# A change to a kernel

A Trainium2 kernel in raw Bass. Each change is traced through the code before it is run; then its result is given, and at the end why.

## The inputs

The reference program's inputs, by name, type and shape:

~~~text
x: float32 [3125, 128]
src: int32 [100000]
dst: int32 [100000]
edge_attr_16: float32 [100000, 16]
edge_attr_6: float32 [100000, 6]
L0_gnn_W: float32 [128, 128]
L0_gnn_a: float32 [4, 80]
L1_gnn_W_neigh: float32 [128, 128]
L1_gnn_b_neigh: float32 [128]
L1_gnn_W_self: float32 [128, 128]
L1_gnn_b_self: float32 [128]
L2_gnn_Wg: float32 [128, 128]
L2_gnn_Ws: float32 [128, 128]
L2_gnn_bg: float32 [128]
L2_gnn_W1: float32 [128, 512]
L2_gnn_b1: float32 [512]
L2_gnn_W2: float32 [512, 512]
L2_gnn_b2: float32 [512]
L2_gnn_W3: float32 [512, 128]
L2_gnn_b3: float32 [128]
L3_gnn_W: float32 [128, 128]
L3_gnn_b: float32 [128]
L3_gnn_We: float32 [6, 128]
L3_gnn_be: float32 [128]
~~~

## The kernel

This version passes the check below. Parts that the changes do not touch are left out, as marked.

~~~python
import concourse.bass as bass
from concourse import mybir
from contextlib import ExitStack
FP32 = mybir.dt.float32
BF16 = mybir.dt.bfloat16
FP16 = mybir.dt.float16
I32 = mybir.dt.int32
ALU = mybir.AluOpType
ACT = mybir.ActivationFunctionType
AX = mybir.AxisListType.X
ds = bass.ds
N = 3125
E = 100000
F = 128
# ... lines 15 to 18 left out
TS = 96
NT = -(-N // TS)
LAST = N - TS * (NT - 1)
NPAD = NT * TS
EP, EC = 125, 800
# ... lines 24 to 36 stand in the diff
E6C = 3 * EF3
OCOL = TS + E6C
HCOL = 64
FAR = 20000.0
# ... lines 41 to 47 left out
class Steps:
    def __init__(self, eng, sem):
        self.eng, self.sem, self.n, self.at = eng, sem, 0, 0
    def done(self, ins):
        ins.then_inc(self.sem, 1)
        self.n += 1
    def wait(self):
        self.eng.wait_ge(self.sem, self.at + self.n)
    def __call__(self, ins):
        self.done(ins)
        self.wait()
def gnn_stack(nc, x, src, dst, ea16, ea6, W0, a0, Wn, bn, Wsf, bs, Wg, Ws, bg, W1, b1, W2, b2, W3, b3, W4, b4, We, be, out):
    ctx = ExitStack()
    with ctx:
        def sb(name, shape, dt=FP32):
            return ctx.enter_context(nc.sbuf_tensor(name, shape, dt))
        def sem(name):
            return ctx.enter_context(nc.semaphore(name))
# ... lines 66 to 68 left out
        records = dram("records", [CH * NC, W])
        counts = dram("counts", [NT, TS, DW], FP16)
        arenaA = sb("arenaA", [128, NC * W])
        arenaB = sb("arenaB", [128, EC * W])
        arenaC = sb("arenaC", [128, 6 * EC + 500])
        ident = sb("ident", [128, 128])
        identb = sb("identb", [128, 128], BF16)
        ones = sb("ones", [128, 128])
# ... lines 77 to 85 stand in the diff
        xT, esum = arenaD[:, 0:NPAD], arenaD[:, NPAD:2 * NPAD]
        w0s = sb("w0s", [F, F])
        w0T = sb("w0T", [F, F])
        ablk = sb("ablk", [F, 2 * HEADS])
        edgeblk = sb("edgeblk", [128, 8 * HEADS])
        wcat = sb("wcat", [F, F + 2 * HEADS])
        wnT = sb("wnT", [F, F])
        wsT = sb("wsT", [F, F])
        wgs = sb("wgs", [F, 2, F])
        w4s = sb("w4s", [F, F])
        wext = sb("wext", [128, F])
        brow1 = sb("brow1", [2, F])
        brow3 = sb("brow3", [1, F])
# ... lines 99 to 107 stand in the diff
        smalls = sb("smalls", [128, 2, 48])
        ea16s = arenaA[0:EP, 0:EC * EF0]
        rec = arenaB[0:EP, :].rearrange("p (c w) -> p c w", w=W)
# ... lines 111 to 118 stand in the diff
        HE = EC // 2 * EF3
        ysflat = ys[:, :, :].rearrange("p t f -> p (t f)")
        e6h = [ysflat[0:EP, 0:HE], esum[0:EP, 0:HE]]
# ... lines 122 to 138 stand in the diff
        zerow = arenaC[:, 6 * EC - BANK:6 * EC]
        lut = arenaD[0:TS, 2 * NPAD - NC * 6:2 * NPAD].bitcast(BF16).rearrange("p (c h) -> p c h", h=12)
        o = 0
        stat = arenaC[:, o:o + UN * GR * 64].bitcast(BF16).rearrange("p (s f) -> p s f", f=128); o += UN * GR * 64
        statf = arenaC[:, o:o + UN * GR * TS].rearrange("p (s f) -> p s f", f=TS); o += UN * GR * TS
# ... lines 144 to 158 left out
        BW = BT * TS
# ... lines 160 to 163 left out
        acc = [ctx.enter_context(nc.psum_tensor(f"acc{b}", [128, BANK], FP32)) for b in range(8)]
        psT = acc[7][0:TS, 0:256].bitcast(BF16).rearrange("p (j e) -> p j e", j=GR)
        psS = acc[7][:, 256:256 + GR * HEADS * 3]
        ld_ends, ld_x, ld_e16, ld_e6, ld_w, ld_w2, ld_w3 = (
            sem(n) for n in ("ld_ends", "ld_x", "ld_e16", "ld_e6", "ld_w", "ld_w2", "ld_w3"))
        pool_step, pool_passed, consts, sent_done, e6_split = (sem(n) for n in ("pool_step", "pool_passed", "consts", "sent_done", "e6_split"))
        prep_in, prep_out = sem("prep_in"), sem("prep_out")
# ... lines 171 to 185 stand in the diff
        xh_ready, halves_ready, xT_in, xT_ready = (sem(n) for n in ("xh_ready", "halves_ready", "xT_in", "xT_ready"))
        tile_used, neigh_out, deg_in, deg_out = (sem(n) for n in ("tile_used", "neigh_out", "deg_in", "deg_out"))
        blk_ready, blk_used, out_done = sem("blk_ready"), sem("blk_used"), sem("out_done")
        mlp_in, mlp_out = sem("mlp_in"), sem("mlp_out")
        TURNS = NG // UN
        block = ctx.enter_context(nc.Block())
        @block.sync
        def _(sp):
            for lo, hi in ((0, 112), (112, EP)):
                sp.dma_start(srci[lo:hi, :], src.rearrange("(p c) -> p c", p=EP)[lo:hi, :]).then_inc(ld_ends, 16)
                sp.dma_start(dsti[lo:hi, :], dst.rearrange("(p c) -> p c", p=EP)[lo:hi, :]).then_inc(ld_ends, 16)
            sp.wait_ge(consts, 1)
            sp.dma_start(xs[0:TS, 0:NT - 1, :], x[0:TS * (NT - 1), :].rearrange("(t p) f -> p t f", p=TS)).then_inc(ld_x, 16)
            sp.dma_start(xs[0:LAST, NT - 1, :], x[TS * (NT - 1):N, :]).then_inc(ld_x, 16)
            sp.dma_start(w0s[:, :], W0).then_inc(ld_w, 16)
# ... lines 201 to 204 left out
            for j in range(8):
                sp.dma_start(edgeblk[EF0 * j:EF0 * j + EF0, HEADS * j:HEADS * j + HEADS],
                             a0[:, 2 * HF:2 * HF + EF0].rearrange("h d -> d h"), allow_slow_non_contiguous=True).then_inc(ld_w, 16)
            for lo, hi in ((0, 112), (112, EP)):
                sp.dma_start(ea16s[lo:hi, :], ea16.rearrange("(p c) d -> p (c d)", p=EP)[lo:hi, :]).then_inc(ld_e16, 16)
# ... lines 210 to 218 stand in the diff
                            (brow1[1:2, :], bs.rearrange("(a f) -> a f", a=1)),
                            (brow3[0:1, :], b3.rearrange("(a f) -> a f", a=1)),
                            (bcol[:, 0:1], bg.rearrange("(p a) -> p a", a=1)),
# ... lines 222 to 227 left out
                sp.dma_start(to, frm, allow_slow_non_contiguous=True).then_inc(ld_w2, 16)
            for k in range(TP):
                sp.wait_ge(piece_ready, k + 1)
                sp.dma_start(table[k * TT * TS:(k + 1) * TT * TS, :].rearrange("(t p) f -> p t f", p=TS),
                             tpiece).then_inc(piece_done, 16)
# ... lines 233 to 245 stand in the diff
                sp.dma_start(to, frm).then_inc(ld_w3, 16)
            for lay in range(3):
                if lay:
                    sp.wait_ge(tile_used, NT * lay)
                sp.dma_start(ring0, counts[0, :, :]).then_inc(count_in[AR], 16)
                for s in range(AR):
                    sp.dma_start(ring[:, s, :], counts[1 + s, :, :]).then_inc(count_in[s], 16)
                with sp.Fori(1, (NT - 1) // AR) as i:
                    for s in range(AR):
                        sp.wait_ge(tile_used, i * AR + (NT * lay + 2 + s - AR))
                        sp.dma_start(ring[:, s, :],
                                     counts[ds(i * AR + (1 + s), 1), :, :].rearrange("t p d -> p (t d)")).then_inc(count_in[s], 16)
            sp.wait_ge(x_ready, 4)
            sp.dma_start(out[0:TS * (NT - 1), :].rearrange("(t p) f -> p t f", p=TS), xs[0:TS, 0:NT - 1, :]).then_inc(out_done, 16)
            sp.dma_start(out[TS * (NT - 1):N, :], xs[0:LAST, NT - 1, :]).then_inc(out_done, 16)
            sp.wait_ge(out_done, 32)
        @block.gpsimd
        def _(pool):
# ... lines 264 to 270 left out
            nc.gpsimd.memset(zerob[:, :], 0.0).then_inc(consts, 1)
            step.done(nc.gpsimd.memset(ones[:, :], 1.0))
            step.done(nc.gpsimd.memset(ident[:, :], 0.0))
            step.done(nc.gpsimd.memset(degsel[:, :], 0.0))
            step(nc.gpsimd.memset(tril[:, :], 1.0))
            step.done(nc.gpsimd.affine_select(out=tril[:, :], in_=tril[:, :], compare_op=ALU.is_gt, fill=0.0,
# ... lines 277 to 288 stand in the diff
            pool.sem_inc(consts, 1)
            pool.wait_ge(ld_e6, 64)
            for k in range(2):
                e = e6h[k].rearrange("p (c d) -> p c d", d=EF3)
                to = recb[:, k * (EC // 2):(k + 1) * (EC // 2), :]
                for part in range(3):
                    at = 2 * R_E6 + EF3 * part
# ... lines 296 to 311 stand in the diff
                    pool.sem_inc(pool_passed, 1)
                    for s in range(HALF):
# ... lines 314 to 325 stand in the diff
                c0 = i * SLOTS + k * GR
                step(nc.gpsimd.tensor_copy(
                    rowid[:, k * GR:(k + 1) * GR],
                    recs[:, ds(c0, GR), R_DST:R_DST + 1].rearrange("p c w -> p (c w)").bitcast(I32)))
                pool.sem_inc(pool_passed, 1)
# ... lines 331 to 336 left out
            with pool.Fori(1, TURNS) as i:
                step.at = i * UN - UN
                for k in range(UN):
                    pool.wait_ge(msg_ready, i * UN + (k + 1 - UN))
                    gather(i, k)
        @block.tensor
        def _(pe):
            pe.wait_ge(consts, 2)
            pe.wait_ge(ld_w, 16 * (1 + 2 * HEADS + 8))
            nc.tensor.transpose(acc[0][:, 0:F], w0s[:, :], ident[:, :]).then_inc(prep_in, 1)
# ... lines 347 to 349 left out
            nc.tensor.transpose(acc[2][:, 0:F], wnT[:, :], ident[:, :]).then_inc(prep_in, 1)
            nc.tensor.transpose(acc[3][:, 0:F], wsT[:, :], ident[:, :]).then_inc(prep_in, 1)
            pe.wait_ge(prep_out, 4)
            pe.wait_ge(ld_x, 32)
            def turn_x(q, first):
                if q == 8:
                    pe.wait_ge(xT_ready, first + 1)
# ... lines 357 to 362 left out
            for t in range(NT):
                if t >= 4:
                    pe.wait_ge(prep_out, 4 + t - 3)
# ... lines 366 to 373 stand in the diff
                    last = nc.tensor.transpose(acc[5][:, k * EP:(k + 1) * EP], ein[:, k * 128:(k + 1) * 128], ident[0:EP, 0:EP])
                last.then_inc(eT_in, 1)
                pe.wait_ge(eT_out, i + 1)
                for k in range(4):
                    last = nc.tensor.matmul(acc[6][0:EP, k * 32:(k + 1) * 32], eT[:, k * EP:(k + 1) * EP], edgeblk[:, :],
# ... lines 379 to 382 left out
            pe.wait_ge(lut_in, 1)
# ... lines 384 to 386 left out
            last.then_inc(lut_pe, 1)
            pe.wait_ge(lut_act, 1)
            for k in range(24):
                if k >= 4:
                    pe.wait_ge(lut_act, k - 2)
                nc.tensor.matmul(acc[k % 4][0:TS, 0:NC // 2], s3T[:, k // 2, :], inTile[:, (k % 2) * (NC // 2):(k % 2 + 1) * (NC // 2)],
                                 start=True, stop=True).then_inc(lut_pe, 1)
            pe.wait_ge(lut_act, 25)
            pe.wait_ge(el_out, EC // 32)
            pe.wait_ge(prep_out, 4 + NT)
            pe.wait_ge(offs_read, 1)
            pe.wait_ge(zero_ready, 1)
            for b in range(7):
                last = nc.tensor.matmul(acc[b][:, :], zerob[:, :], zerow[:, :].bitcast(BF16)[:, 0:BANK], start=True, stop=False, skip_group_check=True)
            def turn_stat(i, k):
                pe.wait_ge(stat_ready, i * UN + k + 1)
                if not (isinstance(i, int) and i * UN + k == 0):
                    pe.wait_ge(looked, i * UN + k)
                for j in range(GR):
                    last = nc.tensor.transpose(psT[:, j, :], stat[:, (k % UN) * GR + j, 0:TS], identb[:, :])
                last.then_inc(turned, 1)
            def look_up(i, k):
                pe.wait_ge(dT_ready, i * UN + k + 1)
                for j in range(GR):
                    c = (i * UN + k) * GR + j
# ... lines 412 to 439 stand in the diff
            turn(0)
            with pe.Fori(1, TURNS - 1) as i:
                turn(i)
            turn(TURNS - 1, last=True)
            for lay in range(3):
# ... lines 445 to 458 left out
                def count_tile(k, tile, start):
                    for h, half in enumerate((xh, xl)):
                        for b, (at, n) in enumerate(DB):
                            last = nc.tensor.matmul(acc[b][:, 0:n], half[:, ds(k, 1), :].rearrange("p t f -> p (t f)"),
                                                    tile[:, at:at + n], start=start and h == 0, stop=False,
                                                    skip_group_check=True)
# ... lines 465 to 472 left out
                for q in range(NB):
                    tiles = range(q * BT, min(NT, q * BT + BT))
                    n = len(tiles) * TS
                    cols = slice(q * BW, q * BW + n)
                    if lay == 1:
                        at = 9 * q
# ... lines 479 to 515 left out
        def _(act):
# ... lines 517 to 524 left out
            def copy_xT(first):
                for q in range(NB):
                    n = min(NPAD - q * BW, BW)
                    act.wait_ge(xT_in, first + q + 1)
                    nc.scalar.copy(xT[:, q * BW:q * BW + n], acc[q % 8][:, 0:n]).then_inc(xT_ready, 1)
            copy_xT(0)
            for t in range(NT):
# ... lines 532 to 537 left out
                nc.scalar.copy(ssrc[:, t, :], acc[t % 4][0:TS, TW:TW + HEADS]).then_inc(prep_out, 1)
            act.wait_ge(ld_e16, 32)
            def edge_logits(i):
                nc.scalar.copy(ein[:, :], ea16s[:, ds(i * 512, 512)]).then_inc(ein_ready, 1)
                act.wait_ge(eT_in, i + 1)
                nc.scalar.copy(eT[:, :], acc[5][:, 0:4 * EP]).then_inc(eT_out, 1)
                act.wait_ge(el_in, i + 1)
                nc.scalar.copy(rec[:, ds(i * 32, 32), R_EA:R_EA + HEADS],
                               acc[6][0:EP, 0:128].rearrange("p (c h) -> p c h", h=HEADS)).then_inc(el_out, 1)
# ... lines 547 to 551 left out
            def copy_stat(i, k):
                act.wait_ge(turned, i * UN + k + 1)
                s = (k % UN) * GR
                nc.scalar.copy(dT[:, s:s + GR, :], psT[:, :, :]).then_inc(dT_ready, 1)
# ... lines 556 to 584 stand in the diff
                        copy_stat(i, k + 2)
# ... lines 586 to 606 stand in the diff
            turn(0)
            with act.Fori(1, TURNS - 1) as i:
                turn(i)
            turn(TURNS - 1, last=True)
            act.wait_ge(main_done, NC)
# ... lines 612 to 616 left out
            for lay in range(4):
# ... lines 618 to 625 left out
                if lay != 1:
                    act.wait_ge(tile_used, NT * (lay + 1))
                    for b, (at, n) in enumerate(DB):
                        nc.scalar.mul(neT[:, at:at + n], acc[b][:, 0:n], 1.0 / XS).then_inc(neigh_out, 1)
                else:
                    for q in range(NB):
                        n = min(NPAD - q * BW, BW)
                        at = 9 * q
                        act.wait_ge(mlp_in, at + 1)
                        nc.scalar.activation(h0[:, 0:n], acc[7][:, 0:n], ACT.Relu, bias=bcol[:, 0:1]).then_inc(mlp_out, 1)
                        for m in range(KH):
                            act.wait_ge(mlp_in, at + 2 + m)
                            nc.scalar.activation(h1[:, m, 0:n], acc[m][:, 0:n], ACT.Tanh, bias=bcol[:, 1 + m:2 + m]).then_inc(mlp_out, 1)
                        for m in range(KH):
                            act.wait_ge(mlp_in, at + 6 + m)
                            nc.scalar.activation(h2[:, m, 0:n], acc[4 + m][:, 0:n], ACT.Tanh, bias=bcol[:, 1 + KH + m:2 + KH + m]).then_inc(mlp_out, 1)
        @block.vector
        def _(dve):
            step = Steps(dve, dve_step)
# ... lines 645 to 687 stand in the diff
                if part < 2:
                    step(V.tensor_tensor(ssrc[:, :, :], ssrc[:, :, :], s3[:, :, :, part], ALU.subtract))
            step(V.memset(mf[0:1, 0, :], 0.0))
# ... lines 691 to 713 stand in the diff
            dve.wait_ge(maps_ready, 1)
            dve.wait_ge(consts, 3)
            dve.wait_ge(recs_in, 16)
            V.memset(zerow[:, :], 0.0).then_inc(zero_ready, 1)
            def stat_group(i, k):
# ... lines 719 to 728 stand in the diff
                z = smalls[:, k % 2, 0:16]
                z3 = z.rearrange("p (j h) -> p j h", h=HEADS)
                dve.wait_ge(src_logits, i * UN + k + 1)
                V.tensor_reduce(z, psS[:, :].rearrange("p (a b) -> p a b", b=3), AX, ALU.add).then_inc(looked, 1)
# ... lines 733 to 741 left out
                V.tensor_tensor(z3, z3, m.rearrange("p (j a) -> p j a", a=1).to_broadcast([128, GR, HEADS]), ALU.subtract).then_inc(shifted, 1)
            def messages(i, k):
# ... lines 744 to 751 left out
                if not (isinstance(i, int) and i * UN + k < 2):
                    dve.wait_ge(main_done, (i * UN + k) * GR - GR)
# ... lines 754 to 757 left out
            def one_hot(i, k, j):
                c = (i * UN + k) * GR + j
                if not (isinstance(i, int) and c < GR):
                    dve.wait_ge(main_done, c - (GR - 1))
                V.tensor_scalar(hot[j], iotad[:, :], recs[:, ds(c, 1), R_DC:R_DC + 1].rearrange("p c w -> p (c w)"),
                                None, ALU.is_equal).then_inc(hot_ready, 1)
# ... lines 764 to 781 left out
            before = step.n
            with dve.Fori(1, TURNS - 1) as i:
                step.at = i * PER_TURN - PER_TURN
                turn(i)
                assert step.n == before + PER_TURN
# ... lines 787 to 793 stand in the diff
            V.tensor_scalar(scr, yr, 0.0, None, ALU.min).then_inc(elu_in, 1)
            dve.wait_ge(elu_in, 1)
            step(V.scalar_tensor_tensor(yr, yr, 0.0, xr, ALU.max, ALU.add))
            dve.wait_ge(elu_exp, 1)
            step(V.scalar_tensor_tensor(yr, scr, -1.0, yr, ALU.add, ALU.add))
            def wide(v):
                return v.rearrange("p (t a) -> p t a", a=1).to_broadcast([TS, NT, F])
            def norm():
# ... lines 802 to 806 left out
                V.tensor_scalar(st[0:TS, 0, :], st[0:TS, 0, :], 1.0 / F, EPS, ALU.mult, ALU.add).then_inc(root_in, 1)
            for lay in range(4):
# ... lines 809 to 811 left out
                V.tensor_tensor(xr, xr, wide(st[0:TS, 2, :]), ALU.mult).then_inc(x_ready, 1)
# ... lines 813 to 816 left out
                V.scalar_tensor_tensor(xl, xr, XS, xh, ALU.mult, ALU.subtract).then_inc(halves_ready, 1)
# ... lines 818 to 858 left out
~~~

## The check

Each version is built for the chip and then run in the instruction-level simulator with its race detector on. The run must end, and the outputs must be finite and agree with the reference within bounds. A version can fail by a data race, a semaphore race, a deadlock, NaN or inf, wrong values, a read of memory that it has not written, or a refusal by the build. The simulator fills memory that was never written with NaN and refuses most reads of bytes that still belong to an earlier tile.

## Change 1, to the kernel above

~~~diff
--- before.py
+++ after.py
@@ -24,13 +24,17 @@
 CH = 128
 GR = 4
 UN = 4
-NC = -(-(E // CH + NT) // (GR * UN)) * GR * UN
+NBIN = 2 * NT
+NC = -(-(E // CH + NBIN) // (GR * UN)) * GR * UN
 NG = NC // GR
 SLOTS = GR * UN
 BANK = 512
 DW = 3136
 DB = [(b * BANK, min(BANK, DW - b * BANK)) for b in range(-(-DW // BANK))]
-CEN = 1562
+HB = 3
+LOW = HB * BANK
+HW_ = DW - LOW
+BLOCKS = [64, 96, 160, 240, 240]
 W = 16
 R_DST, R_DC, R_SL, R_EA, R_E6 = 0, 1, 2, 3, 7
 TW = F + HEADS
@@ -77,9 +81,9 @@
         zerob = sb("zerob", [128, 128], BF16)
         tril = sb("tril", [128, 128])
         degsel = sb("degsel", [128, F])
-        iotad = sb("iotad", [128, DW], FP16)
+        iotad = sb("iotad", [128, HW_], FP16)
         iotas = sb("iotas", [128, TS], BF16)
-        binid = sb("binid", [128, NT])
+        binid = sb("binid", [128, NBIN])
         xs = sb("xs", [128, NT, F])
         ys = sb("ys", [128, NT, F])
         arenaD = sb("arenaD", [128, 2 * NPAD])
@@ -99,9 +103,10 @@
         bcol = sb("bcol", [F, 1 + 2 * KH])
         ssrc = sb("ssrc", [TS, NT, HEADS])
         s3 = sb("s3", [TS, NT, HEADS, 3], BF16)
-        bins = sb("bins", [128, 8, NT])
-        binsi = sb("binsi", [128, NT], I32)
-        tmap = sb("tmap", [1, 3, NC + 1], I32)
+        bins = sb("bins", [128, 6, NBIN])
+        carry = sb("carry", [EP, NBIN])
+        binsi = sb("binsi", [128, NBIN], I32)
+        tmap = sb("tmap", [1, 2, NC + 1], I32)
         st = sb("st", [128, 3, NT])
         places = sb("places", [EP, 2, SLOTS], I32)
         rowid = sb("rowid", [128, SLOTS], I32)
@@ -111,8 +116,14 @@
         recb = arenaB[0:EP, :].bitcast(BF16).rearrange("p (c w) -> p c w", w=2 * W)
         parts = [arenaC[0:EP, k * EC:(k + 1) * EC] for k in range(6)]
         srci, dsti = parts[0].bitcast(I32), parts[1].bitcast(I32)
-        mask, cum, srcf, tidf, pos, zero = parts
-        posi, parti = parts[5].bitcast(I32), parts[1].bitcast(I32)
+        srcf, half, tidf, work, pos = parts[0], parts[1], parts[2], parts[3], parts[4]
+        posi = parts[5].bitcast(I32)
+        MB = max(BLOCKS)
+        binb = parts[0][:, 0:EC // 2].bitcast(BF16)
+        masks = [parts[0][:, EC // 2 + k * MB // 2:EC // 2 + (k + 1) * MB // 2] for k in range(2)]
+        cums = [parts[1][:, k * MB:(k + 1) * MB] for k in range(2)]
+        zero = parts[2][:, 0:MB]
+        whole = [parts[2][:, (k + 1) * MB:(k + 2) * MB].bitcast(I32) for k in range(2)]
         eT = arenaC[:, 6 * EC:6 * EC + 4 * EP]
         ein = xT[0:EP, 0:512]
         batch = xT[0:EP, 512:512 + 2 * SLOTS * W].rearrange("p (h s w) -> p h s w", h=2, s=SLOTS)
@@ -122,17 +133,20 @@
         TP = 3
         TT = NT // TP
         tpiece = ysflat[0:TS, HE:HE + TT * TW].rearrange("p (t w) -> p t w", w=TW)
-        SP_ = 24
-        sent = esum[:, HE:HE + NC // SP_ * W].rearrange("p (c w) -> p c w", w=W)
+        SC = (NPAD - HE) // W
+        PADS = -(-NC // SC)
+        sent = esum[:, HE:HE + SC * W].rearrange("p (c w) -> p c w", w=W)
         mf = arenaC[0:NT, 0:3 * (NC + 1)].rearrange("p (k c) -> p k c", k=3)
         s3T = arenaC[0:NT, 3 * (NC + 1):3 * (NC + 1) + 6 * TS].bitcast(BF16).rearrange("p (k s) -> p k s", k=12)
+        assert 3 * (NC + 1) + 6 * TS <= 5 * EC
         inTile = arenaC[0:NT, 6 * EC:6 * EC + NC // 2].bitcast(BF16)
         endc = bins[0:NT, 0, 0:2]
+        beside = bins[0:NT, 1, 0:NT]
         recs = arenaA[:, :].rearrange("p (c w) -> p c w", w=W)
         recsb = arenaA[:, :].bitcast(BF16).rearrange("p (c w) -> p c w", w=2 * W)
-        hot = [arenaB[:, s * DW // 2:(s + 1) * DW // 2].bitcast(FP16) for s in range(GR)]
-        o = GR * DW // 2
-        stage = arenaB[0:TS, o:o + DW].bitcast(FP16); o += DW
+        hot = [arenaB[:, s * HW_ // 2:(s + 1) * HW_ // 2].bitcast(FP16) for s in range(GR)]
+        o = GR * HW_ // 2
+        stage = arenaB[0:TS, o:o + DW // 2].bitcast(FP16); o += DW // 2
         msg = arenaB[:, o:o + 2 * GR * F].rearrange("p (s f) -> p s f", f=F); o += 2 * GR * F
         gt = arenaB[:, o:o + SLOTS * TW].rearrange("p (s w) -> p s w", w=TW); o += SLOTS * TW
         assert o <= EC * W
@@ -171,15 +185,17 @@
         piece_ready, piece_done = sem("piece_ready"), sem("piece_done")
         ein_ready, eT_in, eT_out, el_in, el_out = (sem(n) for n in ("ein_ready", "eT_in", "eT_out", "el_in", "el_out"))
         dve_step, act_step, act_passed = sem("dve_step"), sem("act_step"), sem("act_passed")
-        totals_ready, prefix_in, rank_done = (sem(n) for n in ("totals_ready", "prefix_in", "rank_done"))
+        totals_ready, prefix_in = (sem(n) for n in ("totals_ready", "prefix_in"))
         maps_ready, recs_in = sem("maps_ready"), sem("recs_in")
         scattered = [sem(f"scattered{h}") for h in range(2)]
         gathered = [sem(f"gathered{s}") for s in range(SLOTS)]
         stat_ready, statf_ready, turned, dT_ready = (sem(n) for n in ("stat_ready", "statf_ready", "turned", "dT_ready"))
         src_logits, looked, shifted, exped, msg_ready = (sem(n) for n in ("src_logits", "looked", "shifted", "exped", "msg_ready"))
-        hot_ready, main_done, evac_done, stage_free, stored = (
-            sem(n) for n in ("hot_ready", "main_done", "evac_done", "stage_free", "stored"))
-        lut_in, lut_pe, lut_act, banks_free = (sem(n) for n in ("lut_in", "lut_pe", "lut_act", "banks_free"))
+        hot_ready, main_done, copied, six_out, six_zero, released = (
+            sem(n) for n in ("hot_ready", "main_done", "copied", "six_out", "six_zero", "released"))
+        half_out, half_stored, half_free = ([sem(f"{n}{h}") for h in ("low", "high")] for n in ("out_", "stored_", "free_"))
+        ranked = sem("ranked")
+        lut_in, lut_pe, lut_act = (sem(n) for n in ("lut_in", "lut_pe", "lut_act"))
         offs_read, zero_ready, chunk_ids, esum_ready = (sem(n) for n in ("offs_read", "zero_ready", "chunk_ids", "esum_ready"))
         count_in = [sem(f"count_in{s}") for s in range(AR + 1)]
         elu_in, elu_exp, root_in, root_out, x_ready = (sem(n) for n in ("elu_in", "elu_exp", "root_in", "root_out", "x_ready"))
@@ -210,9 +226,10 @@
                 for k in range(2):
                     sp.dma_start(e6h[k][lo:hi, :],
                                  ea6.rearrange("(p c) d -> p (c d)", p=EP)[lo:hi, k * HE:(k + 1) * HE]).then_inc(ld_e6, 16)
-            for k in range(SP_):
-                sp.dma_start(records.rearrange("(p c) w -> p c w", c=NC)[:, k * (NC // SP_):(k + 1) * (NC // SP_), :],
-                             sent).then_inc(sent_done, 16)
+            for k in range(PADS):
+                n = min(SC, NC - k * SC)
+                sp.dma_start(records.rearrange("(p c) w -> p c w", c=NC)[:, k * SC:k * SC + n, :],
+                             sent[:, 0:n, :]).then_inc(sent_done, 16)
             for to, frm in ((wnT[:, :], Wn), (wsT[:, :], Wsf),
                             (wgs[:, 0, :], Wg), (wgs[:, 1, :], Ws), (w4s[:, :], W4),
                             (brow1[0:1, :], bn.rearrange("(a f) -> a f", a=1)),
@@ -233,13 +250,14 @@
             for h in range(2):
                 sp.wait_ge(scattered[h], 8 * EC)
             sp.dma_start(arenaA[:, :], records.rearrange("(p c) w -> p (c w)", c=NC)).then_inc(recs_in, 16)
-            sp.sem_inc(stage_free, 2)
+            for h in range(2):
+                sp.sem_inc(half_free[h], 1)
             with sp.Fori(0, NT) as t:
-                sp.wait_ge(evac_done, t + 1)
-                sp.dma_start(counts[ds(t, 1), :, :].rearrange("t p d -> p (t d)"),
-                             stage[:, ds((t % 2) * DW, DW)]).then_inc(stored, 16)
-                sp.wait_ge(stored, t * 16 + 16)
-                sp.sem_inc(stage_free, 1)
+                for h, (lo, hi) in enumerate(((0, LOW), (LOW, DW))):
+                    sp.wait_ge(half_out[h], t + 1)
+                    sp.dma_start(counts[ds(t, 1), :, lo:hi].rearrange("t p d -> p (t d)"), stage[:, lo:hi]).then_inc(half_stored[h], 16)
+                    sp.wait_ge(half_stored[h], t * 16 + 16)
+                    sp.sem_inc(half_free[h], 1)
             sp.wait_ge(main_done, NC)
             sp.wait_ge(msg_ready, NG)
             for to, frm in ((w1s, W1), (w2s, W2.rearrange("(k p) n -> p k n", p=F)), (w3s, W3.rearrange("(k p) n -> p k n", p=F))):
@@ -277,12 +295,12 @@
                                               base=0, pattern=[[1, 128]], channel_multiplier=-1))
             step.done(nc.gpsimd.affine_select(out=degsel[:, :], in_=degsel[:, :], compare_op=ALU.not_equal, fill=1.0,
                                               base=-OCOL, pattern=[[0, F]], channel_multiplier=1))
-            step.done(nc.gpsimd.iota(binid[:, :], pattern=[[1, NT]], base=0, channel_multiplier=0,
+            step.done(nc.gpsimd.iota(binid[:, :], pattern=[[1, NBIN]], base=0, channel_multiplier=0,
                                      allow_small_or_imprecise_dtypes=True))
             step(nc.gpsimd.affine_select(out=ident[:, :], in_=ident[:, :], compare_op=ALU.not_equal, fill=1.0,
                                          base=0, pattern=[[-1, 128]], channel_multiplier=1))
             nc.gpsimd.tensor_copy(identb[:, :], ident[:, :]).then_inc(consts, 1)
-            step.done(nc.gpsimd.iota(iotad[:, :], pattern=[[1, DW]], base=-CEN, channel_multiplier=0,
+            step.done(nc.gpsimd.iota(iotad[:, :], pattern=[[1, HW_]], base=0, channel_multiplier=0,
                                      allow_small_or_imprecise_dtypes=True))
             step(nc.gpsimd.iota(iotas[:, :], pattern=[[1, TS]], base=0, channel_multiplier=0,
                                      allow_small_or_imprecise_dtypes=True))
@@ -296,16 +314,12 @@
                     step(nc.gpsimd.tensor_copy(to[:, :, at:at + EF3], e))
                     if part < 2:
                         step(nc.gpsimd.tensor_tensor(e, e, to[:, :, at:at + EF3], ALU.subtract))
-            pool.wait_ge(sent_done, 16 * SP_)
-            pool.wait_ge(rank_done, 1)
-            nc.gpsimd.iota(mf[:, 1, :], pattern=[[1, NC + 1]], base=0, channel_multiplier=0,
-                           allow_small_or_imprecise_dtypes=True).then_inc(chunk_ids, 1)
-            pool.wait_ge(el_out, EC // 32)
+            pool.wait_ge(sent_done, 16 * PADS)
             HALF = SLOTS
             def scatter(i):
                 for h in range(2):
                     c0 = i * (2 * HALF) + h * HALF
-                    if not isinstance(i, int):
+                    if not (isinstance(i, int) and i == 0):
                         pool.wait_ge(scattered[h], i * (16 * HALF))
                     step.done(nc.gpsimd.tensor_copy(places[:, h, :], posi[:, ds(c0, HALF)]))
                     step(nc.gpsimd.tensor_copy(batch[:, h, :, :], rec[:, ds(c0, HALF), :]))
@@ -314,12 +328,25 @@
                         nc.gpsimd.indirect_dma_start(
                             out=records, out_offset=bass.IndirectOffsetOnAxis(ap=places[:, h, s:s + 1], axis=0),
                             in_=batch[:, h, s, :], in_offset=None).then_inc(scattered[h], 16)
-            scatter(0)
-            with pool.Fori(1, EC // (2 * HALF)) as i:
-                step.at = i * 4 - 4
-                scatter(i)
-            step.n += 2 * (EC // HALF) - 8
+            start = 0
+            before = step.n
+            for blk, cols in enumerate(BLOCKS):
+                pool.wait_ge(ranked, blk + 1)
+                pool.wait_ge(el_out, (start + cols) // 32)
+                if start + cols == EC:
+                    nc.gpsimd.iota(mf[:, 1, :], pattern=[[1, NC + 1]], base=0, channel_multiplier=0,
+                                   allow_small_or_imprecise_dtypes=True).then_inc(chunk_ids, 1)
+                first, end = start // (2 * HALF), (start + cols) // (2 * HALF)
+                if blk == 0:
+                    scatter(0)
+                    first = 1
+                step.n = before + 4
+                with pool.Fori(first, end) as i:
+                    step.at = i * 4 - 4
+                    scatter(i)
+                start += cols
             step.at = 0
+            step.n = before + 2 * (EC // HALF)
             pool.wait_ge(recs_in, 16)
             pool.wait_ge(piece_done, 16 * TP)
             def gather(i, k):
@@ -366,8 +393,8 @@
                 nc.tensor.matmul(acc[t % 4][0:TS, 0:F + 2 * HEADS], xT[:, t * TS:(t + 1) * TS], wcat[:, :],
                                  start=True, stop=True).then_inc(prep_in, 1)
             pe.wait_ge(totals_ready, 1)
-            nc.tensor.matmul(acc[4][0:EP, 0:NT], tril[0:EP, 0:EP], bins[0:EP, 0, :], start=True, stop=True)
-            nc.tensor.matmul(acc[4][:, 64:64 + NT], ones[0:EP, :], bins[0:EP, 0, :], start=True, stop=True).then_inc(prefix_in, 1)
+            nc.tensor.matmul(acc[4][0:EP, 0:NBIN], tril[0:EP, 0:EP], bins[0:EP, 0, :], start=True, stop=True)
+            nc.tensor.matmul(acc[4][:, 128:128 + NBIN], ones[0:EP, :], bins[0:EP, 0, :], start=True, stop=True).then_inc(prefix_in, 1)
             def edge_logits(i):
                 pe.wait_ge(ein_ready, i + 1)
                 for k in range(4):
@@ -412,28 +439,42 @@
                     last = nc.tensor.matmul(psS[:, j * 12:(j + 1) * 12], dT[:, (k % UN) * GR + j, :],
                                             lut[:, ds(c, 1), :].rearrange("p c h -> p (c h)"), start=True, stop=True)
                 last.then_inc(src_logits, 1)
-            def main(i, k, chunks):
-                pe.wait_ge(msg_ready, i * UN + k + 1)
-                pe.wait_ge(statf_ready, i * UN + k + 1)
-                for j in chunks:
-                    c = (i * UN + k) * GR + j
-                    s = (k % UN) * GR + j
-                    pe.wait_ge(banks_free, c + 1)
-                    pe.wait_ge(hot_ready, c + 1)
-                    for b, (at, n) in enumerate(DB):
-                        nc.tensor.matmul(acc[b][:, 0:n], stat[:, s, :], hot[j][:, at:at + n], start=False, stop=False,
-                                         skip_group_check=True)
-                    nc.tensor.matmul(acc[6][0:TS, HCOL:HCOL + F], statf[:, s, :], msg[:, (k % 2) * GR + j, :],
-                                     start=False, stop=False, skip_group_check=True).then_inc(main_done, 1)
+            def products(i, k, j, high):
+                s = (k % UN) * GR + j
+                pe.wait_ge(hot_ready, (i * UN + k) * GR + (j + 1))
+                for b, (at, n) in enumerate(DB[HB:] if high else DB[:HB]):
+                    nc.tensor.matmul(acc[b + HB * high][:, 0:n], stat[:, s, :], hot[j][:, b * BANK:b * BANK + n],
+                                     start=False, stop=False, skip_group_check=True)
+                nc.tensor.matmul(acc[6][0:TS, HCOL:HCOL + F], statf[:, s, :], msg[:, (k % 2) * GR + j, :],
+                                 start=False, stop=False, skip_group_check=True).then_inc(main_done, 1)
+            def group(i, k, ahead, chunk):
+                for j in range(GR):
+                    chunk(j)
+                    if ahead and j == 0:
+                        turn_stat(i, k + 2)
+                    if ahead and j == 1:
+                        look_up(i, k + 2)
             def turn(i, last=False):
                 for k in range(UN):
-                    main(i, k, (0,))
-                    if not (last and k + 2 >= UN):
-                        turn_stat(i, k + 2)
-                    main(i, k, (1,))
-                    if not (last and k + 2 >= UN):
-                        look_up(i, k + 2)
-                    main(i, k, (2, 3))
+                    ahead = not (last and k + 2 >= UN)
+                    pe.wait_ge(msg_ready, i * UN + k + 1)
+                    pe.wait_ge(statf_ready, i * UN + k + 1)
+                    code = pe.value_load(tmap[0:1, 1, ds(i * UN + k, 1)], min_val=0, max_val=NBIN + 1)
+                    with pe.If(code == 0):
+                        def chunk(j):
+                            own = pe.value_load(tmap[0:1, 0, ds((i * UN + k) * GR + j, 1)], min_val=1, max_val=NBIN + 1)
+                            pe.wait_ge(released, own)
+                            with pe.If(own % 2 == 1):
+                                products(i, k, j, 0)
+                            with pe.Else():
+                                products(i, k, j, 1)
+                        group(i, k, ahead, chunk)
+                    with pe.Else():
+                        pe.wait_ge(released, code)
+                        with pe.If(code % 2 == 1):
+                            group(i, k, ahead, lambda j: products(i, k, j, 0))
+                        with pe.Else():
+                            group(i, k, ahead, lambda j: products(i, k, j, 1))
             for k in range(2):
                 turn_stat(0, k)
                 look_up(0, k)
@@ -556,29 +597,43 @@
                 if not (isinstance(i, int) and i * UN + k < UN):
                     act.wait_ge(main_done, (i * UN + k) * GR - (UN - 1) * GR)
                 nc.scalar.copy(statf[:, s:s + GR, :], stat[:, s:s + GR, 0:TS]).then_inc(statf_ready, 1)
+            def evacuate(code, high):
+                banks = list(enumerate(DB))[HB:2 * HB] if high else list(enumerate(DB))[:HB]
+                for b, (at, n) in banks:
+                    last = nc.scalar.copy(stage[:, at:at + n], acc[b][0:TS, 0:n])
+                last.then_inc(copied, 1)
+                act.wait_ge(copied, code)
+                for b, (at, n) in banks:
+                    last = nc.scalar.copy(acc[b][0:TS, 0:n], zerow[0:TS, 0:n])
+                last.then_inc(half_out[high], 1)
             def check_chunk(i, k, j):
                 c = (i * UN + k) * GR + j
-                ends = act.value_load(tmap[0:1, 1, ds(c, 1)], min_val=0, max_val=1)
-                with act.If(ends != 0):
-                    tile = act.value_load(tmap[0:1, 0, ds(c, 1)], min_val=0, max_val=NT - 1)
+                now = act.value_load(tmap[0:1, 0, ds(c, 1)], min_val=1, max_val=NBIN + 1)
+                then = act.value_load(tmap[0:1, 0, ds(c + 1, 1)], min_val=1, max_val=NBIN + 1)
+                with act.If(now != then):
+                    code = act.value_load(tmap[0:1, 0, ds(c, 1)], min_val=1, max_val=NBIN)
+                    order = (code + 1) // 2
                     act.wait_ge(main_done, c + 1)
-                    act.wait_ge(stage_free, tile + 1)
-                    for b, (at, n) in enumerate(DB):
-                        nc.scalar.copy(stage[:, ds((tile % 2) * DW + at, n)], acc[b][0:TS, 0:n])
-                    nc.scalar.copy(ys[0:TS, ds(tile, 1), :].rearrange("p t f -> p (t f)"), acc[6][0:TS, HCOL:HCOL + F]).then_inc(act_step, 1)
-                    act.wait_ge(act_step, tile + 1)
-                    for b in range(7):
-                        n = BANK if b < 6 else HCOL + F
-                        last = nc.scalar.copy(acc[b][0:TS, 0:n], zerow[0:TS, 0:n])
-                    last.then_inc(evac_done, 1)
-                    act.wait_ge(evac_done, tile + 1)
-                    act.sem_inc(act_passed, 1)
-                act.sem_inc(banks_free, 1)
+                    with act.If(now % 2 == 1):
+                        act.wait_ge(half_free[0], order)
+                        evacuate(code, 0)
+                    with act.Else():
+                        act.wait_ge(half_free[1], order)
+                        nc.scalar.copy(stage[:, 2 * LOW:DW], acc[6][0:TS, 0:DW - 2 * LOW])
+                        nc.scalar.copy(ys[0:TS, ds(order - 1, 1), :].rearrange("p t f -> p (t f)"), acc[6][0:TS, HCOL:HCOL + F]).then_inc(six_out, 1)
+                        act.wait_ge(six_out, order)
+                        nc.scalar.copy(acc[6][0:TS, 0:HCOL + F], zerow[0:TS, 0:HCOL + F]).then_inc(six_zero, 1)
+                        act.wait_ge(six_zero, order)
+                        act.wait_ge(half_out[0], order)
+                        act.sem_inc(released, 1)
+                        evacuate(code, 1)
+                        act.wait_ge(half_out[1], order)
+                        act.sem_inc(released, 1)
             def turn(i, last=False):
                 for k in range(UN):
                     if not (last and k + 1 >= UN):
                         exp_group(i, k + 1)
-                    ending = act.value_load(tmap[0:1, 2, ds(i * UN + k, 1)], min_val=0, max_val=GR)
+                    ending = act.value_load(tmap[0:1, 1, ds(i * UN + k + NG, 1)], min_val=0, max_val=GR)
                     with act.If(ending != 0):
                         check_chunk(i, k, 0)
                     if not (last and k + 2 >= UN):
@@ -586,21 +641,6 @@
                     with act.If(ending != 0):
                         for j in range(1, GR):
                             check_chunk(i, k, j)
-                    with act.If(ending == 0):
-                        act.sem_inc(banks_free, GR)
-            act.wait_ge(lut_pe, 1)
-            for k in range(2):
-                last = nc.scalar.copy(s3T[:, k * 6:k * 6 + 6, :], acc[k][0:NT, :].bitcast(BF16)[:, 0:6 * TS].rearrange("p (k s) -> p k s", k=6))
-            last.then_inc(lut_act, 1)
-            for k in range(24):
-                act.wait_ge(lut_pe, k + 2)
-                last = nc.scalar.copy(lut[:, (k % 2) * (NC // 2):(k % 2 + 1) * (NC // 2), k // 2], acc[k % 4][0:TS, 0:NC // 2])
-                last.then_inc(lut_act, 1)
-            act.wait_ge(lut_act, 25)
-            act.sem_inc(lut_in, 1)
-            act.wait_ge(maps_ready, 1)
-            act.wait_ge(zero_ready, 1)
-            act.sem_inc(banks_free, 1)
             copy_stat(0, 0)
             exp_group(0, 0)
             copy_stat(0, 1)
@@ -645,43 +685,66 @@
             V = nc.vector
             dve.wait_ge(ld_ends, 64)
             step.done(V.tensor_copy(rec[:, :, R_DST].bitcast(I32), dsti))
-            step.done(V.tensor_scalar(rec[:, :, R_DC], dsti, float(-CEN), None, ALU.add))
-            step.done(V.tensor_copy(srcf, srci))
-            step(V.tensor_scalar(pos.bitcast(I32), srci, 5, None, ALU.logical_shift_right))
-            step(V.tensor_scalar(tidf, pos.bitcast(I32), 1.0 / 3, -1.0 / 3, ALU.mult, ALU.add))
+            step.done(V.tensor_copy(work, srci))
+            step.done(V.tensor_scalar(pos, dsti, float(LOW), -float(LOW), ALU.is_ge, ALU.mult))
+            step(V.tensor_scalar(posi, srci, 5, None, ALU.logical_shift_right))
+            step.done(V.tensor_tensor(rec[:, :, R_DC], pos, dsti, ALU.add))
+            step(V.tensor_scalar(tidf, posi, 1.0 / 3, -1.0 / 3, ALU.mult, ALU.add))
             step(V.tensor_scalar(tidf, tidf, RNE, None, ALU.add))
             step(V.tensor_scalar(tidf, tidf, -RNE, None, ALU.add))
-            step(V.scalar_tensor_tensor(rec[:, :, R_SL], tidf, float(-TS), srcf, ALU.mult, ALU.add))
+            step(V.scalar_tensor_tensor(rec[:, :, R_SL], tidf, float(-TS), work, ALU.mult, ALU.add))
+            step.done(V.tensor_scalar(half, pos, -1023.0 / LOW, 1.0, ALU.mult, ALU.add))
+            step(V.tensor_scalar(work, pos, -0.5 / LOW, None, ALU.mult))
+            step.done(V.tensor_tensor(work, work, tidf, ALU.add))
+            dve.wait_ge(consts, 2)
+            step.wait()
+            for t in range(NT):
+                step(V.scalar_tensor_tensor(pos, tidf, binid[0:EP, t:t + 1], half, ALU.is_equal, ALU.mult,
+                                            accum_out=bins[0:EP, 1, t:t + 1]))
+            step(V.tensor_copy(binsi[0:EP, 0:NT], bins[0:EP, 1, 0:NT]))
+            step.done(V.tensor_scalar(binsi[0:EP, NT:NBIN], binsi[0:EP, 0:NT], 10, None, ALU.logical_shift_right))
+            step.done(V.tensor_scalar(binb, work, 2.0, None, ALU.mult))
+            step(V.tensor_scalar(binsi[0:EP, 0:NT], binsi[0:EP, 0:NT], 1023, None, ALU.bitwise_and))
             step.done(V.memset(zero, 0.0))
-            step(V.memset(pos, 0.0))
-            dve.wait_ge(consts, 2)
-            for b in range(NT):
-                step(V.tensor_scalar(mask, tidf, binid[0:EP, b:b + 1], 0.0, ALU.is_equal, ALU.add, accum_out=bins[0:EP, 0, b:b + 1]))
-            V.tensor_copy(bins[0:EP, 1, :], bins[0:EP, 0, :]).then_inc(totals_ready, 1)
+            V.tensor_copy(bins[0:EP, 0, :].rearrange("p (t h) -> p h t", h=2),
+                          binsi[0:EP, :].rearrange("p (h t) -> p h t", h=2)).then_inc(totals_ready, 1)
+            dve.wait_ge(totals_ready, 1)
+            step.wait()
             dve.wait_ge(prefix_in, 1)
-            step(V.tensor_scalar(bins[:, 2, :], acc[4][:, 64:64 + NT], float(CH - 1), None, ALU.add))
+            step(V.tensor_scalar(bins[:, 2, :], acc[4][:, 128:128 + NBIN], float(CH - 1), None, ALU.add))
             step(V.tensor_copy(binsi[:, :], bins[:, 2, :]))
             step(V.tensor_scalar(binsi[:, :], binsi[:, :], 7, None, ALU.logical_shift_right))
+            step.done(V.memset(bins[:, 5, :], 0.0))
             step(V.tensor_copy(bins[:, 3, :], binsi[:, :]))
             step(V.tensor_scalar(bins[:, 3, :], bins[:, 3, :], 1.0, None, ALU.max))
-            step(V.memset(bins[:, 5, :], 0.0))
             step(V.tensor_tensor_scan(bins[:, 4, :], bins[:, 3, :], bins[:, 5, :], 0.0, ALU.add, ALU.add))
-            step(V.tensor_tensor(bins[:, 6, :], bins[:, 4, :], bins[:, 3, :], ALU.subtract))
-            step(V.tensor_scalar(bins[:, 6, :], bins[:, 6, :], float(CH), -1.0, ALU.mult, ALU.add))
-            V.tensor_tensor(bins[0:EP, 7, :], bins[0:EP, 6, :], acc[4][0:EP, 0:NT], ALU.add).then_inc(offs_read, 1)
+            step(V.tensor_tensor(bins[:, 2, :], bins[:, 4, :], bins[:, 3, :], ALU.subtract))
+            step(V.tensor_scalar(bins[:, 2, :], bins[:, 2, :], float(CH), -1.0, ALU.mult, ALU.add))
+            V.tensor_tensor(carry[:, :], bins[0:EP, 2, :], acc[4][0:EP, 0:NBIN], ALU.add).then_inc(offs_read, 1)
             dve.wait_ge(offs_read, 1)
-            for b in range(NT):
-                step(V.tensor_scalar(mask, tidf, binid[0:EP, b:b + 1], None, ALU.is_equal))
-                step(V.tensor_tensor_scan(cum, mask, zero, bins[0:EP, 7, b:b + 1], ALU.add, ALU.add))
-                step(V.tensor_tensor(cum, cum, mask, ALU.mult))
-                step(V.tensor_tensor(pos, pos, cum, ALU.add))
-            step(V.tensor_copy(posi, pos))
-            step.done(V.tensor_scalar(parti, posi, CH - 1, None, ALU.bitwise_and))
-            step(V.tensor_scalar(mask.bitcast(I32), posi, 7, None, ALU.logical_shift_right))
-            step(V.tensor_copy(srcf, mask.bitcast(I32)))
-            step(V.tensor_copy(tidf, parti))
-            step(V.scalar_tensor_tensor(pos, tidf, float(NC), srcf, ALU.mult, ALU.add))
-            V.tensor_copy(posi, pos).then_inc(rank_done, 1)
+            start = 0
+            for cols in BLOCKS:
+                at = slice(start, start + cols)
+                for b in range(0, NBIN, 2):
+                    for u in range(2):
+                        step.done(V.tensor_scalar(masks[u].bitcast(BF16)[:, 0:cols], binb[:, at], binid[0:EP, b + u:b + u + 1], None, ALU.is_equal))
+                    step.wait()
+                    for u in range(2):
+                        step.done(V.tensor_tensor_scan(cums[u][:, 0:cols], masks[u].bitcast(BF16)[:, 0:cols], zero[:, 0:cols],
+                                                       carry[:, b + u:b + u + 1], ALU.add, ALU.add))
+                    step.wait()
+                    for u in range(2):
+                        step.done(V.tensor_copy(carry[:, b + u:b + u + 1], cums[u][:, cols - 1:cols]))
+                        step(V.copy_predicated(pos[:, at], masks[u].bitcast(mybir.dt.int16)[:, 0:cols], cums[u][:, 0:cols]))
+                step(V.tensor_copy(posi[:, at], pos[:, at]))
+                step.done(V.tensor_scalar(whole[0][:, 0:cols], posi[:, at], CH - 1, None, ALU.bitwise_and))
+                step(V.tensor_scalar(whole[1][:, 0:cols], posi[:, at], 7, None, ALU.logical_shift_right))
+                step.done(V.tensor_copy(cums[0][:, 0:cols], whole[0][:, 0:cols]))
+                step(V.tensor_copy(cums[1][:, 0:cols], whole[1][:, 0:cols]))
+                step(V.scalar_tensor_tensor(pos[:, at], cums[0][:, 0:cols], float(NC), cums[1][:, 0:cols], ALU.mult, ALU.add))
+                V.tensor_copy(posi[:, at], pos[:, at]).then_inc(ranked, 1)
+                start += cols
+            dve.wait_ge(ranked, len(BLOCKS))
             dve.wait_ge(prep_out, 4 + NT)
             for part in range(3):
                 step(V.tensor_copy(s3[:, :, :, part], ssrc[:, :, :]))
@@ -691,23 +754,24 @@
             dve.wait_ge(chunk_ids, 1)
             for k in range(2):
                 if k:
-                    step(V.tensor_copy(bins[:, 5, :], bins[:, 4, :]))
-                    step(V.memset(bins[:, 5, NT - 1:NT], FAR))
+                    step(V.tensor_copy(beside, bins[0:NT, 4, 1:NBIN:2]))
+                    step(V.memset(beside[:, NT - 1:NT], FAR))
                 else:
-                    step(V.tensor_tensor(bins[:, 5, :], bins[:, 4, :], bins[:, 3, :], ALU.subtract))
-                step(V.tensor_tensor(bins[0:NT, 6, :], bins[0:NT, 5, :], ident[0:NT, 0:NT], ALU.mult))
-                step(V.tensor_reduce(endc[:, k:k + 1], bins[0:NT, 6, :], AX, ALU.add))
+                    step(V.tensor_tensor(beside, bins[0:NT, 4, 0:NBIN:2], bins[0:NT, 3, 0:NBIN:2], ALU.subtract))
+                step(V.tensor_tensor(bins[0:NT, 2, 0:NT], beside, ident[0:NT, 0:NT], ALU.mult))
+                step(V.tensor_reduce(endc[:, k:k + 1], bins[0:NT, 2, 0:NT], AX, ALU.add))
             step(V.tensor_scalar(mf[:, 2, 0:NC], mf[:, 1, 0:NC], endc[:, 0:1], None, ALU.is_ge))
             dve.wait_ge(el_out, EC // 32)
             V.scalar_tensor_tensor(inTile, mf[:, 1, 0:NC], endc[:, 1:2], mf[:, 2, 0:NC], ALU.is_lt, ALU.mult).then_inc(lut_in, 1)
-            for b in range(NT):
+            for b in range(NBIN):
                 step(V.scalar_tensor_tensor(mf[0:1, 0, :], mf[0:1, 1, :], bins[0:1, 4, b:b + 1], mf[0:1, 0, :], ALU.is_ge, ALU.add))
-            m = mf[0:1, 0, :]
-            step.done(V.tensor_scalar(tmap[:, 0, 0:NC], m[:, 0:NC], float(NT - 1), None, ALU.min))
-            step.done(V.tensor_tensor(tmap[:, 1, 0:NC], m[:, 1:NC + 1], m[:, 0:NC], ALU.subtract))
-            m4 = m[:, 0:NC].rearrange("p (g j) -> p g j", j=GR)
-            e4 = m[:, 1:NC + 1].rearrange("p (g j) -> p g j", j=GR)
-            step(V.tensor_tensor(tmap[:, 2, 0:NG].rearrange("p (g j) -> p g j", j=1), e4[:, :, GR - 1:GR], m4[:, :, 0:1], ALU.subtract))
+            step.done(V.tensor_scalar(tmap[:, 0, :], mf[0:1, 0, :], 1.0, None, ALU.add))
+            m4 = mf[0:1, 0, 0:NC].rearrange("p (g j) -> p g j", j=GR)
+            e4 = mf[0:1, 0, 1:NC + 1].rearrange("p (g j) -> p g j", j=GR)
+            one = mf[0:1, 2, 0:NG].rearrange("p (g j) -> p g j", j=1)
+            step.done(V.tensor_tensor(tmap[:, 1, NG:2 * NG].rearrange("p (g j) -> p g j", j=1), e4[:, :, GR - 1:GR], m4[:, :, 0:1], ALU.subtract))
+            step(V.tensor_tensor(one, m4[:, :, GR - 1:GR], m4[:, :, 0:1], ALU.is_equal))
+            step(V.scalar_tensor_tensor(tmap[:, 1, 0:NG].rearrange("p (g j) -> p g j", j=1), m4[:, :, 0:1], 1.0, one, ALU.add, ALU.mult))
             dve.wait_ge(lut_in, 2)
             step(V.memset(stat[:, :, :], 0.0))
             V.memset(stat[:, :, OCOL:OCOL + 2], 1.0).then_inc(maps_ready, 1)
@@ -719,10 +783,9 @@
                 s = (k % UN) * GR
                 if not (isinstance(i, int) and i * UN + k < UN):
                     dve.wait_ge(main_done, (i * UN + k) * GR - (UN - 1) * GR)
-                for j in range(GR):
-                    c = (i * UN + k) * GR + j
-                    V.tensor_scalar(stat[:, s + j, 0:TS], iotas[:, :], recs[:, ds(c, 1), R_SL:R_SL + 1].rearrange("p c w -> p (c w)"),
-                                    None, ALU.is_equal)
+                V.tensor_tensor(stat[:, s:s + GR, 0:TS],
+                                iotas[:, :].rearrange("p (a f) -> p a f", a=1).to_broadcast([128, GR, TS]),
+                                recs[:, ds((i * UN + k) * GR, GR), R_SL:R_SL + 1].to_broadcast([128, GR, TS]), ALU.is_equal)
                 V.tensor_copy(stat[:, s:s + GR, TS:OCOL],
                               recsb[:, ds((i * UN + k) * GR, GR), 2 * R_E6:2 * R_E6 + E6C]).then_inc(stat_ready, 1)
             def logits(i, k):
@@ -787,7 +850,8 @@
             step.at = 0
             step.n = before + PER_TURN * (TURNS - 2)
             turn(TURNS - 1, last=True)
-            dve.wait_ge(evac_done, NT)
+            for h in range(2):
+                dve.wait_ge(half_out[h], NT)
             dve.wait_ge(esum_ready, 1)
             step.done(V.memset(neT[:, DW:NPAD], 0.0))
             V.memset(esum[:, DW:NPAD], 0.0).then_inc(esum_ready, 1)
~~~

### Trace

1. Inventory, in diff order.
 - Constants: `NBIN = 2 * NT`, a new `NC`, `HB`, `LOW`, `HW_` and `BLOCKS`; `CEN` goes.
 - Tiles: `iotad`, `binid`, `bins`, `binsi` and `tmap` change shape; `carry` is new.
 - Views: arenaC gets `binb`, `masks`, `cums`, `zero` and `whole`; `beside` is new; `sent`, `mf`, `hot` and `stage` change.
 - Semaphores: `rank_done`, `evac_done`, `stage_free`, `stored` and `banks_free` go; `copied`, `six_out`, `six_zero`, `released`, `half_*` and `ranked` come.
 - SP: padding in `PADS` stores; counts stored in two halves.
 - Pool: iota sizes; scatter in five blocks gated on `ranked` and `el_out`.
 - PE: prefix products over 66 bins; `products`, `group`, and `turn` branching on `tmap`.
 - ACT: `evacuate`, a new `check_chunk`; 15 lines around the lookup table are removed.
 - DVE: packed histogram, blocked ranking, tile maps, a broadcast `stat_group`, final waits on `half_out`.

2. Sizes. N = 3125 and TS = 96 give NT = 33, NBIN = 66 and NPAD = 3168. `NC` goes from 816 to ceil(847/16)*16 = 848, so NG = 212 and TURNS = 53. LOW = 1536 and HW_ = 1600. Per partition, arenaA grows 2048 bytes, `bins` 528, `carry` 264, `binid` and `binsi` 132 each; `iotad` shrinks 3072 and `tmap` goes from 9804 to 6792. The sum falls, so space is not at issue.

3. Does any arena view overrun? `mf` takes 3*849 = 2547 columns and `s3T` 576 more, ending at 3123, below 4000. `inTile` ends at 4800 + 424 = 5224, inside 5300. `lut` starts at 6336 - 5088 = 1248; `batch` ends at 512 + 512 = 1024. `tmap[:, 1, NG:2 * NG]` ends at 424 of 849. These views fit.

4. Padding stores. W = 16 with R_E6 = 7 leaves nine words, 18 bf16 values, so EF3 = 6 and HE = 2400. SC = 768/16 = 48 and PADS = 18; the last store has n = 848 - 816 = 32. Pool waits `16 * PADS` = 288, matching 18 stores. The fill of `sent` is on left-out lines and is not judged.

5. Histogram. For a high destination `pos` is -1536, so `half` is 1 + 1023 = 1024; a low one gives 1. The packed sum is at most 800*1024 = 819200, below 2^24, which the fp32 datapath holds exactly. Shift by 10 and mask by 1023 split it, since a count is at most 800. `zero` lies over `tidf`, but the last reader of `tidf` in the `for t in range(NT)` loop was stepped before `step.done(V.memset(zero, 0.0))`. `binb` is over `srci`, whose readers were also stepped. No overlap fault here.

6. Ranking blocks and scatter. 64+96+160+240+240 = 800. Block 0 has end = 2: `scatter(0)`, then Fori(1, 2). At i = 1, `step.at` = 0 with `step.n = before + 4`, the count of steps already done. Block 1 runs i = 2 to 4; at i = 2, `at` = 4, so the base is before + 8, again right. `el_out` thresholds are 2, 5, 10, 17.5 floored only if odd: 560/32 = 17 while 17*32 = 544. Does that fourth block scatter logits not yet written? Starts are 0, 64, 160, 320, 560, 800.

7. Correction and follow-up to step 6: block 3 ends at 560, wait value 17 covers columns 0 to 543, yet `end` = 560 // 32 = 17, so its loop stops at i = 16, columns up to 543. The last block starts at first = 560 // 32 = 17 and runs to 24, with `el_out` 25. All 25 iterations occur once, and each reads only written columns. `pool.wait_ge(el_out, (start + cols) // 32)` and `end` floor alike, so the question closes.

8. The removed ACT lines. The hunk header `-586,21 +641,6` removes 15 lines. They include `act.wait_ge(lut_pe, 1)`, two copies into `s3T` with `last.then_inc(lut_act, 1)`, 24 copies into `lut` each with `last.then_inc(lut_act, 1)`, `act.wait_ge(lut_act, 25)`, `act.sem_inc(lut_in, 1)`, and the waits on `maps_ready` and `zero_ready`. Were they moved? The next hunk is `-645 +685`: the offset drops from 55 to 40, exactly the 15 lines, and no `+` line anywhere names `lut_act`, `s3T` or `sem_inc(lut_in`. The removed increments total 1 + 24 = 25, the whole count that the waits ask for.

9. PE side, unchanged: `pe.wait_ge(lut_in, 1)` is met by DVE's `inTile` instruction with `.then_inc(lut_in, 1)`. PE transposes and raises `lut_pe` to 1. Then `pe.wait_ge(lut_act, 1)` sees 0. The only printed instructions that raise `lut_act` were those removed, so PE stays here. It never reaches the zeroing matmuls, `turn_stat(0, 0)` or any `turned` increment.

10. DVE side: after building `tmap` it meets `dve.wait_ge(lut_in, 2)`. Its own increment gives 1; the second was `act.sem_inc(lut_in, 1)`, removed. DVE stops before `maps_ready` and before `stat_ready`. This is independent of the PE stall.

11. ACT side: it now goes to `copy_stat(0, 0)`, which begins `act.wait_ge(turned, i * UN + k + 1)`, that is, 1. PE raises `turned` only beyond its stall, so ACT waits too. Pool waits `msg_ready` in its gathers, or earlier, and SP waits `half_out[0]` at 1. All engines end in waits that nothing can satisfy.

12. Could something be reported before this stop? Without the copies `s3T` would hold only stale data, but its readers are the 24 PE matmuls behind `lut_act`; `lut` is read only in `look_up`. ACT's `value_load` of `tmap` no longer follows a direct `maps_ready` wait, yet it stands after `copy_stat(0, 0)`. Neither read is reached.

13. Remaining early accesses. The prefix outputs use acc[4] columns 0:66 and 128:194, apart and within the bank, and DVE reads them after `prefix_in`. The chunk-id iota overwrites old rank views in the last block, after `ranked` = 5, whose increment is on the last instruction of DVE's stepped chain. `copy_predicated` takes an int16 mask over fp32 data; the Trainium skill does not say whether that pair of dtypes is refused, which leaves a small doubt. Its operands all start at partition 0, so the quadrant rule is respected.

14. Weighing. The new evacuation protocol (`released`, `half_free`) is never exercised. The certain fault on every schedule is the missing `lut_act` and second `lut_in` increment: PE and DVE block for good and the others follow. The forecast is a deadlock.

Verdict before the run: it deadlocks (chance of passing: 2 in 100).

### Result

The version deadlocked.

~~~text
DeadlockException: Deadlock detected!
simulate(): machine quiescent with 48 timeline(s) still parked — deadlock:
  core 0 I-12916: parked on SemWait { wait: SyncWait { sync_type: semaphore, id: 168, ant_name: Some("lut_in"), wait_mode: sem_ge_imm, wait_value: Some(2), wait_reg: None }, receive_overhead_ns: 7 }
  core 0 I-13900: parked on SemWait { wait: SyncWait { sync_type: semaphore, id: 161, ant_name: Some("out_low"), wait_mode: sem_ge_reg, wait_value: None, wait_reg: Some("SP_tmp_132") }, receive_overhead_ns: 0 }
  core 0 I-13943: parked on SemWait { wait: SyncWait { sync_type: semaphore, id: 154, ant_name: Some("msg_ready"), wait_mode: sem_ge_reg, wait_value: None, wait_reg: Some("Pool_tmp_1270") }, receive_overhead_ns: 8 }
  core 0 I-1527: parked on SemWait { wait: SyncWait { sync_type: semaphore, id: 170, ant_name: Some("lut_act"), wait_mode: sem_ge_imm, wait_value: Some(1), wait_reg: None }, receive_overhead_ns: 29 }
[cut]
~~~

## Trying a fix

Steps 8 to 10 found it: the wait for `lut_in` at 2 and the one for `lut_act` at 1 lack ACT's removed increments. A repair restores them before `copy_stat(0, 0)`. The lost `banks_free` start must become 2 on `released`: codes 1 and 2 precede its first printed increment.

~~~diff
--- before.py
+++ after.py
@@ -642,4 +642,17 @@
                         for j in range(1, GR):
                             check_chunk(i, k, j)
+            act.wait_ge(lut_pe, 1)
+            for k in range(2):
+                last = nc.scalar.copy(s3T[:, k * 6:k * 6 + 6, :], acc[k][0:NT, :].bitcast(BF16)[:, 0:6 * TS].rearrange("p (k s) -> p k s", k=6))
+            last.then_inc(lut_act, 1)
+            for k in range(24):
+                act.wait_ge(lut_pe, k + 2)
+                last = nc.scalar.copy(lut[:, (k % 2) * (NC // 2):(k % 2 + 1) * (NC // 2), k // 2], acc[k % 4][0:TS, 0:NC // 2])
+                last.then_inc(lut_act, 1)
+            act.wait_ge(lut_act, 25)
+            act.sem_inc(lut_in, 1)
+            act.wait_ge(maps_ready, 1)
+            act.wait_ge(zero_ready, 1)
+            act.sem_inc(released, 2)
             copy_stat(0, 0)
             exp_group(0, 0)
~~~

The copies give `lut_act` its 25 increments, and the restored `act.sem_inc(lut_in, 1)` gives `lut_in` its second. With `released` starting at 2, codes 1 and 2 pass; each even bin then adds one after the low banks and bank 6 are zeroed and one after the high banks, so codes 3 and 4 pass in turn and 68 covers code 67. The new risk is the evacuation protocol, which runs for the first time and could hide a race; its printed waits look complete. Chance of passing: 85 in 100.

The patched version passed the check.

The run confirms that the restored block, with `released` seeded at 2, lets the whole program end with right values; it was not run on a chip. The patch cures the fault and keeps the new protocol. Its waits on `maps_ready` and `zero_ready` add no order for what follows `copy_stat(0, 0)`, whose wait on `turned` already implies both. The seed was not tested apart from the copies. The forecast's "each even bin" means each even code.

## Why change 1 failed

A wait needs an increment that some engine can still reach: this follows from the code and the message. Before the change ACT's own copies supplied the 25 counts of `lut_act`, its `act.sem_inc(lut_in, 1)` supplied the second count of `lut_in`, and `act.sem_inc(banks_free, 1)` admitted the first chunk. The seed obeys the same rule, though no run showed its absence. A chip would hang too: the Trainium skill's page on debugging hangs lists unsatisfiable semaphore waits as a cause.

The trace in hindsight. Steps 8 to 10 decided it: 15 removed lines, confirmed by the offset falling from 55 to 40, 25 lost `lut_act` increments, and the second `lut_in`. Step 8 has one false remark: a `+` line does name `lut_act`, the one that declares `lut_in, lut_pe, lut_act`; no `+` line increments it, so the finding stands. Step 6 also writes 560/32 as 17 (it is 17.5, floored to 17) and lists the end, 800, among the starts; step 7 settles the block bounds correctly. Recounted and right: NC 848, PADS 18 with a last store of 32, `mf` plus `s3T` ending at 3123, and block 3 stopping at column 543.

One omission: step 14 leaves the `released` protocol unexamined, so the missing seed of 2, by the printed lines a second block, went unnamed. With no seed PE would park before its first products; with a seed of 1 it would park at code 2, since ACT's first increment comes only after the products of code 2.

The pass settles step 13's doubt about the int16 mask as far as build and simulator go. Steps 4 and 11 lean partly on left-out lines (the fill of `sent`, Pool's waits), without effect on the finding.

To carry over. When a change deletes lines, list every increment in them against the waits that remain, and for each wait on a new counting semaphore find enough increments that do not themselves depend on that wait.
